# A change to a kernel

A Trainium2 kernel in raw Bass. Each change is traced through the code before it is run; then its result is given, and at the end why.

## The inputs

The reference program's inputs, by name, type and shape:

~~~text
x: float32 [256, 1024]
src: int32 [8192]
dst: int32 [8192]
L0_gnn_W_hh: float32 [2048, 1024]
L0_gnn_b_hh: float32 [1024]
L0_gnn_W_oo: float32 [2048, 1024]
L0_gnn_b_oo: float32 [1024]
L0_gnn_W_ho: float32 [2048, 1024]
L0_gnn_b_ho: float32 [1024]
L0_gnn_W_a: float32 [1024, 1]
L0_gnn_b_a: float32 [1]
L0_gnn_W_hn: float32 [2048, 1024]
L0_gnn_b_hn: float32 [1024]
L0_gnn_W_on: float32 [2048, 1024]
L0_gnn_b_on: float32 [1024]
L0_ffn_hasher_w: float32 [32, 1024]
L0_ffn_keys: float32 [256, 32]
L0_ffn_values_down: float32 [256, 1024, 32]
L0_ffn_values_up: float32 [256, 32, 1024]
L0_ffn_scale: float32 [1]
~~~

## The kernel

This version passes the check below. Parts that the changes do not touch are left out, as marked.

~~~python
from contextlib import ExitStack
import concourse.bass as bass
from concourse import mybir
from concourse.alu_op_type import AluOpType as ALU
# ... lines 5 to 10 stand in the diff
RMAX = bass.bass_isa.ReduceOp.max
P = 128
N = 256
NT = N // P
D = 1024
C = D // P
HALF = 512
NH = 64
PADN = N + 2 * NH
PADZ = N + NH
E = 8192
ET = E // P
FIRST_TILE = [0, 1, 6, ET]
BATCH = 2 * P
NB = E // BATCH
XP = 256
PD = 32
TOPK = 4
GX = 16
# ... lines 30 to 36 stand in the diff
def gnn_ffn(nc, x, src, dst, W_hh, b_hh, W_oo, b_oo, W_ho, b_ho, W_a, b_a, W_hn, b_hn, W_on, b_on,
            hasher_w, keys, values_down, values_up, scale, out):
    ctx = ExitStack()
    with ctx:
        def sb(name, shape, dt=F32, where=ctx):
            return where.enter_context(nc.sbuf_tensor(name, shape, dt))
        def sem(name):
            return ctx.enter_context(nc.semaphore(name))
        raw = sb("raw", [P, 2, UNIT])
        whi = sb("whi", [P, 2, UNIT], F32R)
        wlo = sb("wlo", [P, 2, UNIT], F32R)
        xt = sb("xt", [P, NT, D])
        nf = sb("nf", [P, NT, D])
        nT_hi = sb("nT_hi", [P, C, PADN], F32R)
        nT_lo = sb("nT_lo", [P, C, PADN], F32R)
        iota = sb("iota", [P, N])
# ... lines 53 to 55 left out
        sel = sb("sel", [5, 5, P])
        bias = sb("bias", [5, D])
        segmax = sb("segmax", [P, N])
        segall = sb("segall", [P, N])
# ... lines 60 to 70 stand in the diff
        stats = sb("stats", [P, NT, 2, 6])
        mv = sb("mv", [P, NT, 2])
        ln = sb("ln", [P, 6, NT])
        with ExitStack() as early:
            idx_rows = sb("idx_rows", [ET, 2, P], I32, early)
            idx_rowf = sb("idx_rowf", [ET, 2, P], F32, early)
            hash_w = sb("hash_w", [PD, D], F32, early)
            keys_n = sb("keys_n", [P, NT, PD], F32, early)
        with ExitStack() as edge:
            tab_hi = sb("tab_hi", [P, 4, D], F32R, edge)
            tab_lo = sb("tab_lo", [P, 4, D], F32R, edge)
            onehot = sb("onehot", [P, 2, 4, BATCH], F32R, edge)
# ... lines 83 to 85 left out
            pen = sb("pen", [P, N], F32, edge)
        with ExitStack() as late:
# ... lines 88 to 98 stand in the diff
        topi = sb("topi", [P, NT, 8], U32)
# ... lines 100 to 104 left out
        act_g = sb("act_g", [P, NT, GX * PD])
        gw = sb("gw", [P, NT, GX * PD])
        gT_hi = sb("gT_hi", [P, BLOCKS, N], F32R)
        gT_lo = sb("gT_lo", [P, BLOCKS, N], F32R)
        ps = ctx.enter_context(nc.psum_tensor("ps", [P, 8 * HALF], F32))
        def bank(b, n=1):
# ... lines 111 to 117 stand in the diff
        batch_loaded = [sem(f"batch_loaded{s}") for s in range(2)]
        loaded = [sem(f"loaded{s}") for s in range(2)]
        hi_ready = [sem(f"hi_ready{s}") for s in range(2)]
        lo_ready = [sem(f"lo_ready{s}") for s in range(2)]
        used = [sem(f"used{s}") for s in range(2)]
        consts = sem("consts")
        pool_chain = sem("pool_chain")
# ... lines 125 to 128 left out
        turned = sem("turned")
        turned_hi = sem("turned_hi")
# ... lines 131 to 139 stand in the diff
        gathered = sem("gathered")
# ... lines 141 to 144 left out
        peak_done = sem("peak_done")
# ... lines 146 to 153 stand in the diff
        pTn_ready = sem("pTn_ready")
        z_ready = sem("z_ready")
# ... lines 156 to 163 stand in the diff
        top_ready = sem("top_ready")
        tope_ready = sem("tope_ready")
        silu_ready = sem("silu_ready")
        gw_ready = sem("gw_ready")
# ... lines 168 to 175 stand in the diff
        unit_source = [rows(w, h, q) for w in (W_hh, W_oo, W_ho) for h in range(2) for q in range(2)]
        unit_source += [rows(w, h, q) for h in range(2) for w in (W_hn, W_on) for q in range(2)]
# ... lines 178 to 208 stand in the diff
                sp.dma_start(out_v[:, t, :], xt[:, t, :]).then_inc(stored, 16)
            sp.wait_ge(stored, 16 * NT)
        @block.gpsimd
        def _(pool):
# ... lines 213 to 217 left out
            nc.gpsimd.memset(ident[:], 0.0).then_inc(pool_chain, 1)
            nc.gpsimd.memset(sel[:], 1.0).then_inc(pool_chain, 1)
            pool.wait_ge(pool_chain, 2)
            constant(nc.gpsimd.affine_select(out=ident[:], in_=ident[:], compare_op=ALU.not_equal, fill=1.0,
                                             base=0, pattern=[[-1, P]], channel_multiplier=1))
            constant(nc.gpsimd.affine_select(out=sel[:], in_=sel[:], compare_op=ALU.is_equal, fill=0.0,
                                             base=0, pattern=[[-1, 5], [0, P]], channel_multiplier=1))
            for T in (nT_hi, nT_lo):
                for at in (0, 3 * NH):
                    constant(nc.gpsimd.memset(T[:, :, at:at + NH].bitcast(F32), 0.0))
            for col, part, base in ((0, 0, NH), (0, NH, 0), (1, 0, P), (1, NH, P + NH)):
                constant(nc.gpsimd.iota(node[part:part + NH, col:col + 1], pattern=[[0, 1]], base=base,
                                        channel_multiplier=1, allow_small_or_imprecise_dtypes=True))
            constant(nc.gpsimd.iota(iota[:], pattern=[[1, N]], base=0, channel_multiplier=0,
# ... lines 232 to 234 left out
            def load_batch(b, s):
                pool.dma_start(idx_b[:, s, 0, :], src[bass.ds(b * BATCH, BATCH)].partition_broadcast(P))\
                    .then_inc(batch_loaded[s], 16)
                pool.dma_start(idx_b[:, s, 1, :], dst[bass.ds(b * BATCH, BATCH)].partition_broadcast(P))\
# ... lines 239 to 241 left out
            with pool.Fori(1, NB // 2) as i:
# ... lines 243 to 245 left out
            pool.wait_ge(seg_done, ET)
            nc.gpsimd.partition_all_reduce(segall[:], segmax[:], P, RMAX).then_inc(segall_ready, 1)
# ... lines 248 to 263 stand in the diff
            act.dma_start(keys_n[:], keys.rearrange("(t p) w -> p t w", p=P)).then_inc(small_loaded, 16)
            for q, b in enumerate((b_hh, b_oo, b_ho, b_hn, b_on)):
                act.dma_start(bias[q:q + 1, :], b.rearrange("(a n) -> a n", a=1)).then_inc(small_loaded, 16)
# ... lines 267 to 269 left out
            def root(k):
# ... lines 271 to 300 stand in the diff
                table_hi(k, 0)
                hi(1, 2 * k + 1)
                hi(0, 2 * k + 2)
                table_hi(k, 1)
            hi(1, 6)
            hi(0, 7)
            hi(1, 7)
# ... lines 308 to 314 stand in the diff
            nc.scalar.activation(pT[:], bank(4, 2).rearrange("p (t n) -> p t n", t=NT)[:, :, 0:N], ACT.Copy)\
                .then_inc(pT_ready, 1)
            act.wait_ge(z_ready, 1)
            nc.scalar.activation(zT_hi[:, :, 0:NH], high_cn[:, :, 0:NH], ACT.Copy)
# ... lines 319 to 325 stand in the diff
            for t in range(NT):
                nc.scalar.activation(tope[:, t, 0:TOPK], tope[:, t, TOPK:2 * TOPK], ACT.Exp,
                                     accum_out=tsum[:, t, 0:1]).then_inc(tope_ready, 1)
# ... lines 329 to 335 stand in the diff
                act.wait_ge(gT_done, g + 1)
# ... lines 337 to 352 stand in the diff
            links = [0]
            def link(ins):
# ... lines 355 to 368 stand in the diff
                for t in range(NT):
                    last = nc.vector.bn_aggr(mv[:, t, :], stats[:, t, :, :].rearrange("p j s -> p (j s)"))
                link(last)
                nc.vector.tensor_scalar(ln[:, 0, :], mv[:, :, 1], EPS, None, ALU.add).then_inc(var_ready, 1)
                dve.wait_ge(root_ready, k + 1)
                link(nc.vector.reciprocal(ln[:, 2, :], ln[:, 1, :]))
                link(nc.vector.tensor_tensor(ln[:, 3, :], ln[:, 0, :], ln[:, 2, :], ALU.mult))
                link(nc.vector.tensor_tensor(ln[:, 4, :], ln[:, 3, :], ln[:, 1, :], ALU.add))
                link(nc.vector.tensor_scalar(ln[:, 3, :], ln[:, 4, :], 0.5, None, ALU.mult))
                link(nc.vector.reciprocal(ln[:, 5, :], ln[:, 3, :]))
                for t in range(NT):
# ... lines 380 to 406 stand in the diff
                    dve.wait_ge(gathered, 2 * b - 2)
                for a in range(2):
                    for j in range(2):
                        last = nc.vector.tensor_scalar(onehot[:, s, 2 * a + j, :], idx_b[:, s, a, :],
                                                       node[:, j:j + 1], None, ALU.is_equal)
                last.then_inc(onehot_ready, 1)
            def edge_tile(i, q):
                dve.wait_ge(gathered, i + 1)
                nc.vector.scalar_tensor_tensor(out=junk[:], in0=bank(2 * q, 2), scalar=0.0, in1=wa_b[:],
                                               op0=ALU.max, op1=ALU.mult,
                                               accum_out=logit[:, bass.ds(i, 1)]).then_inc(dot_done, 1)
                if not isinstance(i, int) or i:
                    dve.wait_ge(seg_done, i)
                nc.vector.tensor_scalar(pen[:], iota[:], idx_col[:, 1, bass.ds(i, 1)], NEVER,
                                        ALU.not_equal, ALU.mult).then_inc(pen_ready, 1)
                dve.wait_ge(pen_ready, i + 1)
                dve.wait_ge(dot_done, i + 1)
                nc.vector.scalar_tensor_tensor(out=segmax[:], in0=pen[:], scalar=logit[:, bass.ds(i, 1)],
                                               in1=segmax[:], op0=ALU.add, op1=ALU.max).then_inc(seg_done, 1)
# ... lines 426 to 430 left out
            for k in range(3):
                lo(1, 2 * k)
                lo(0, 2 * k + 1)
                table_lo(k, 0)
                lo(1, 2 * k + 1)
# ... lines 436 to 442 stand in the diff
            def loop_onehot(it, s):
                dve.wait_ge(batch_loaded[s], 32 * it + 128)
                dve.wait_ge(gathered, 4 * it + 2 * s + 10)
                for a in range(2):
                    for j in range(2):
                        last = nc.vector.tensor_scalar(onehot[:, s, 2 * a + j, :], idx_b[:, s, a, :],
                                                       node[:, j:j + 1], None, ALU.is_equal)
                last.then_inc(onehot_ready, 1)
# ... lines 451 to 463 stand in the diff
                                               in1=segall[:], op0=ALU.is_equal, op1=ALU.mult,
                                               accum_out=peak[:, bass.ds(i, 1)]).then_inc(peak_done, 1)
            for s in range(2):
                edge_peak(s, s)
            with dve.Fori(1, ET // 2) as i:
# ... lines 469 to 471 left out
            dve.wait_ge(peak_done, ET)
            link(nc.vector.tensor_scalar(peak[:], peak[:], ba_b[:, 0:1], None, ALU.add))
# ... lines 474 to 494 stand in the diff
            link(nc.vector.reciprocal(rden[:], rden[:]))
            for t in range(NT):
                last = nc.vector.tensor_tensor(pT[:, t, :], pT[:, t, :], rden[:], ALU.mult)
            last.then_inc(pTn_ready, 1)
            dve.wait_ge(zhi_ready, 1)
            nc.vector.tensor_tensor(zT_lo[:, :, 0:NH], high_cn[:, :, 0:NH], zT_hi[:, :, 0:NH].bitcast(F32),
                                    ALU.subtract)
            nc.vector.tensor_tensor(zT_lo[:, :, 2 * NH:PADZ], high_cn[:, :, NH:N],
# ... lines 503 to 510 stand in the diff
            last.then_inc(x2_ready, 1)
# ... lines 512 to 514 left out
            for t in range(NT):
# ... lines 516 to 524 stand in the diff
            link(nc.vector.tensor_copy(sim[:], bank(2).rearrange("p (t n) -> p t n", t=NT)))
            for t in range(NT):
                last = nc.vector.max(top[:, t, :], sim[:, t, :])
            link(last)
            for t in range(NT):
                nc.vector.tensor_scalar(tope[:, t, TOPK:2 * TOPK], top[:, t, 0:TOPK], top[:, t, 0:1], None,
                                        ALU.subtract)
# ... lines 532 to 534 left out
            link(nc.vector.tensor_copy(topf[:], topi[:]))
            dve.wait_ge(tope_ready, NT)
            link(nc.vector.reciprocal(tsum[:, :, 1], tsum[:, :, 0]))
            for t in range(NT):
                link(nc.vector.tensor_scalar(tope[:, t, 0:TOPK], tope[:, t, 0:TOPK], tsum[:, t, 1:2], None, ALU.mult))
                link(nc.vector.tensor_scalar(route[:, t, :], iota[:], topf[:, t, 0:1], tope[:, t, 0:1],
                                             ALU.is_equal, ALU.mult))
                for k in range(1, TOPK):
                    link(nc.vector.tensor_scalar(rtmp[:, t, :], iota[:], topf[:, t, k:k + 1], tope[:, t, k:k + 1],
                                                 ALU.is_equal, ALU.mult))
                    link(nc.vector.tensor_tensor(route[:, t, :], route[:, t, :], rtmp[:, t, :], ALU.add))
            def weigh(g):
                dve.wait_ge(silu_ready, g + 1)
                for t in range(NT):
                    w = route[:, t, bass.ds(g * GX, GX)].unsqueeze(2).to_broadcast([P, GX, PD])
                    last = nc.vector.tensor_tensor(gw[:, t, :].rearrange("p (n w) -> p n w", n=GX),
                                                   act_g[:, t, :].rearrange("p (n w) -> p n w", n=GX), w, ALU.mult)
                last.then_inc(gw_ready, 1)
            def gT_lo_part(g):
                dve.wait_ge(gThi_ready, g + 1)
                nc.vector.tensor_tensor(gT_lo[:].rearrange("p b n -> p (b n)"), bank(6, 2),
# ... lines 556 to 574 stand in the diff
        def _(pe):
            def transpose(o, i):
                k = i.shape[0]
                return nc.tensor.transpose(o, i, ident[0:k, 0:k])
            def turn(k):
                for t in range(NT):
                    pe.wait_ge(norm_ready, k * NT + t + 1)
# ... lines 582 to 588 stand in the diff
            pe.wait_ge(small_loaded, 16 * 8)
            for a in range(2):
                transpose(bank(0)[:, a * ET:(a + 1) * ET], idx_rowf[:, a, :])
            for c in range(C):
                transpose(bank(1)[:, c * PD:(c + 1) * PD], hash_w[:].rearrange("w (q c) -> w c q", c=C)[:, c, :])
# ... lines 594 to 600 stand in the diff
                nc.tensor.matmul(o, a_lo, b_hi, start=False, stop=False)
# ... lines 602 to 648 stand in the diff
                for half in range(2):
                    nc.tensor.matmul(bank(2 * t + half), sel_cols[:, first:first + P],
# ... lines 651 to 668 stand in the diff
            new_nodes(nT_hi, nT_lo, own, 13, True)
# ... lines 670 to 677 stand in the diff
                                                oh_dst[:, s, part, :], start=start and part == 0,
                                                stop=stop and part == 1)
                last.then_inc(paired, 1)
            pair(0, 0, start=True)
            pair(1, 1)
            with pe.Fori(1, ET // 2 - 1) as i:
                for s in range(2):
                    pair(2 * i + s, s)
            pair(ET - 2, 0)
            pair(ET - 1, 1, stop=True)
            pe.wait_ge(pT_ready, 1)
            for t in range(NT):
                last = nc.tensor.matmul(bank(6)[:, 0:N], ones[:], pT[:, t, :], start=t == 0, stop=t == NT - 1)
            last.then_inc(den_ready, 1)
            pe.wait_ge(pTn_ready, 1)
            for c in range(C):
                for t in range(NT):
                    last = nc.tensor.matmul(high_cn[:, c, :], nf[:, t, :].rearrange("p (q c) -> p c q", c=C)[:, c, :],
# ... lines 696 to 718 stand in the diff
                last = nc.tensor.matmul(bank(2)[:, t * N:(t + 1) * N], hT_sb[:, t * P:(t + 1) * P], keysT[:],
                                        start=True, stop=True)
            last.then_inc(sim_done, 1)
# ... lines 722 to 733 stand in the diff
                    for t in range(NT):
# ... lines 735 to 752 stand in the diff
                nc.tensor.matmul(bank(b), sel[0:1, 1, :], sel_cols[0:1, P:P + HALF], start=True, stop=False)
            with pe.Fori(1, NG) as g:
                pe.wait_ge(silu_ready, g)
# ... lines 756 to 762 stand in the diff
def kernel(**inputs):
# ... lines 764 to 773 left out
    out = nc.dram_tensor("out_0_dram", (N, D), _mybir.dt.float32, kind="ExternalOutput").ap()
# ... lines 775 to 777 left out
~~~

## The check

Each version is built for the chip and then run in the instruction-level simulator with its race detector on. The run must end, and the outputs must be finite and agree with the reference within bounds. A version can fail by a data race, a semaphore race, a deadlock, NaN or inf, wrong values, a read of memory that it has not written, or a refusal by the build. The simulator fills memory that was never written with NaN and refuses most reads of bytes that still belong to an earlier tile.

## Change 1, to the kernel above

~~~diff
--- before.py
+++ after.py
@@ -5,6 +5,7 @@
 F32 = mybir.dt.float32
 F32R = mybir.dt.float32r
 BF16 = mybir.dt.bfloat16
+F16 = mybir.dt.float16
 I32 = mybir.dt.int32
 U32 = mybir.dt.uint32
 ACT = mybir.ActivationFunctionType
@@ -30,7 +31,9 @@
 NG = XP // GX
 UNIT = 4096
 WUNITS = 20
+POOL_UNITS = [(0, 7), (1, 7), (0, 8)]
 SLOT_W = WUNITS // 2
+LAST = SLOT_W + NG
 EPS = 1e-5
 NEVER = -3.0e38
 BLOCKS = GX * PD // P
@@ -60,11 +63,11 @@
         logit = sb("logit", [P, ET])
         peak = sb("peak", [P, ET])
         ex = sb("ex", [P, ET])
-        ex_hi = sb("ex_hi", [P, ET], F32R)
+        ex_16 = sb("ex_16", [P, ET], F16)
+        ex_hi = sb("ex_hi", [P, ET])
         ex_lo = sb("ex_lo", [P, ET])
         idx_col = sb("idx_col", [P, 2, ET])
-        hash_hi = sb("hash_hi", [P, C, PD], F32R)
-        hash_lo = sb("hash_lo", [P, C, PD], F32R)
+        hashT = sb("hashT", [P, C, PD])
         keysT = sb("keysT", [PD, XP])
         scale_b = sb("scale_b", [P, 1])
         ba_b = sb("ba_b", [P, 1])
@@ -88,11 +91,11 @@
             zT_hi = sb("zT_hi", [P, C, PADZ], F32R, late)
             zT_lo = sb("zT_lo", [P, C, PADZ], F32R, late)
             junk2 = sb("junk2", [P, 2, N], F32, late)
-            oh_src = sb("oh_src", [P, 2, N], F32R, late)
-            oh_dst = sb("oh_dst", [P, 2, 2, N], F32R, late)
+            iota16 = sb("iota16", [P, N], F16, late)
+            oh_src = sb("oh_src", [P, 2, N], F16, late)
+            oh_dst = sb("oh_dst", [P, 2, 2, N], F16, late)
             pT = sb("pT", [P, NT, N], F32, late)
             rden = sb("rden", [P, N], F32, late)
-        h_sb = sb("h_sb", [P, NT, PD])
         hT_sb = sb("hT_sb", [PD, N])
         sim = sb("sim", [P, NT, XP])
         top = sb("top", [P, NT, 8])
@@ -111,7 +114,7 @@
             return ps[:, b * HALF:(b + n) * HALF]
         low_cn = bank(0, 4).rearrange("p (c n) -> p c n", c=C)
         high_cn = bank(4, 4).rearrange("p (c n) -> p c n", c=C)
-        x_loaded = sem("x_loaded")
+        x_loaded = [sem(f"x_loaded{t}") for t in range(NT)]
         idx_loaded = sem("idx_loaded")
         small_loaded = sem("small_loaded")
         edge_loaded = sem("edge_loaded")
@@ -131,9 +134,8 @@
         turned_lo = sem("turned_lo")
         idx_float = sem("idx_float")
         smallT = sem("smallT")
-        hash_ready = sem("hash_ready")
         small_ready = sem("small_ready")
-        biased = sem("biased")
+        table_done = sem("table_done")
         tabhi_ready = sem("tabhi_ready")
         tablo_ready = sem("tablo_ready")
         onehot_ready = sem("onehot_ready")
@@ -146,8 +148,7 @@
         diff_ready = sem("diff_ready")
         ex_ready = sem("ex_ready")
         exlo_ready = sem("exlo_ready")
-        ohsrc_ready = sem("ohsrc_ready")
-        ohdst_ready = sem("ohdst_ready")
+        oh_ready = sem("oh_ready")
         paired = sem("paired")
         pT_ready = sem("pT_ready")
         den_ready = sem("den_ready")
@@ -156,8 +157,6 @@
         zhi_ready = sem("zhi_ready")
         zlo_ready = sem("zlo_ready")
         x2_ready = sem("x2_ready")
-        h_done = sem("h_done")
-        h_copied = sem("h_copied")
         hT_done = sem("hT_done")
         hT_copied = sem("hT_copied")
         sim_done = sem("sim_done")
@@ -168,8 +167,11 @@
         gT_done = sem("gT_done")
         gThi_ready = sem("gThi_ready")
         gTlo_ready = sem("gTlo_ready")
+        summed = sem("summed")
         out_ready = sem("out_ready")
         stored = sem("stored")
+        def pair_of(i):
+            return i % 4 if i < FIRST_TILE[2] else (i - FIRST_TILE[2]) % 4
         def rows(w, half, quarter):
             v = w[half * D:(half + 1) * D, :].rearrange("(p c) n -> p c n", c=C)
             return v[:, 4 * quarter:4 * quarter + 4, :]
@@ -178,31 +180,38 @@
         down_v = values_down.rearrange("n (p c) w -> p n (c w)", c=C)
         up_v = values_up.rearrange("n w d -> (n w) d").rearrange("(b q) d -> q b d", q=P)
         raw_down = raw[:, 0, :].rearrange("p (n k) -> p n k", n=GX)
-        raw_up = raw[:, 1, :].rearrange("p (b d) -> p b d", b=BLOCKS)
+        raw_up = [raw[:, s, :].rearrange("p (b d) -> p b d", b=BLOCKS) for s in range(2)]
+        def half(t, s, j, down=False):
+            if down:
+                return t[:, s, :].rearrange("p (n k) -> p n k", n=GX)[:, :, j * 4 * PD:(j + 1) * 4 * PD]
+            return t[:, s, j * UNIT // 2:(j + 1) * UNIT // 2]
         def tokens(t3, c, t):
             return t3[:, c, NH:NH + P] if t == 0 else t3[:, c, 4 * NH:PADN]
-        def token_columns(k):
-            if k == 0:
-                return (NH, NH, NH), (2 * NH, 0, NH), (4 * NH, P, P)
-            return (NH, 0, P), (4 * NH, P, P)
+        def token_columns(k, t):
+            if t == 1:
+                return ((4 * NH, P, P),)
+            return ((NH, NH, NH), (2 * NH, 0, NH)) if k == 0 else ((2 * NH, 0, P),)
         block = ctx.enter_context(nc.Block())
         @block.sync
         def _(sp):
+            x_v = x.rearrange("(t p) n -> p t n", p=P)
+            for t in range(NT):
+                sp.dma_start(xt[:, t, :], x_v[:, t, :]).then_inc(x_loaded[t], 16)
             for u in range(WUNITS):
                 s, n = u % 2, u // 2
                 if n:
-                    sp.wait_ge(lo_ready[s], n)
+                    sp.wait_ge(lo_ready[s], 2 * n)
                 dst_ap = raw[:, s, :].rearrange("p (c n) -> p c n", c=4)
                 sp.dma_start(dst_ap, unit_source[u]).then_inc(loaded[s], 16)
-            sp.wait_ge(lo_ready[0], SLOT_W)
+            sp.wait_ge(lo_ready[0], 2 * SLOT_W)
             sp.dma_start(raw_down, down_v[:, 0:GX, :]).then_inc(loaded[0], 16)
             with sp.Fori(0, NG - 1) as g:
-                sp.wait_ge(lo_ready[0], SLOT_W + 1 + g)
+                sp.wait_ge(lo_ready[0], 2 * g + 2 * (SLOT_W + 1))
                 sp.dma_start(raw_down, down_v[:, bass.ds((g + 1) * GX, GX), :]).then_inc(loaded[0], 16)
-                sp.wait_ge(lo_ready[1], SLOT_W + g)
-                sp.dma_start(raw_up, up_v[:, bass.ds(g * BLOCKS, BLOCKS), :]).then_inc(loaded[1], 16)
-            sp.wait_ge(lo_ready[1], SLOT_W + NG - 1)
-            sp.dma_start(raw_up, up_v[:, (NG - 1) * BLOCKS:NG * BLOCKS, :]).then_inc(loaded[1], 16)
+                sp.wait_ge(lo_ready[1], 2 * g + 2 * SLOT_W)
+                sp.dma_start(raw_up[1], up_v[:, bass.ds(g * BLOCKS, BLOCKS), :]).then_inc(loaded[1], 16)
+            sp.wait_ge(lo_ready[0], 2 * LAST)
+            sp.dma_start(raw_up[0], up_v[:, (NG - 1) * BLOCKS:NG * BLOCKS, :]).then_inc(loaded[0], 16)
             out_v = out.rearrange("(t p) n -> p t n", p=P)
             for t in range(NT):
                 sp.wait_ge(out_ready, t + 1)
@@ -248,16 +257,14 @@
             pool.wait_ge(gathered, ET)
             nc.gpsimd.memset(zT_hi[:, :, NH:2 * NH].bitcast(F32), 0.0).then_inc(pool_chain, 1)
             nc.gpsimd.memset(zT_lo[:, :, NH:2 * NH].bitcast(F32), 0.0).then_inc(pool_chain, 1)
-            for i in range(ET):
-                if i >= 2:
-                    pool.wait_ge(paired, i - 1)
-                nc.gpsimd.tensor_scalar(oh_src[:, i % 2, :], iota[:], idx_col[:, 0, i:i + 1], None,
-                                        ALU.is_equal).then_inc(ohsrc_ready, 1)
+            nc.gpsimd.tensor_copy(iota16[:], iota[:]).then_inc(pool_chain, 1)
+            for s, n in POOL_UNITS:
+                for j in range(2):
+                    pool.wait_ge(hi_ready[s], 2 * n + j + 1)
+                    nc.gpsimd.tensor_tensor(half(wlo, s, j), half(raw, s, j), half(whi, s, j).bitcast(F32),
+                                            ALU.subtract).then_inc(lo_ready[s], 1)
         @block.scalar
         def _(act):
-            x_v = x.rearrange("(t p) n -> p t n", p=P)
-            for t in range(NT):
-                act.dma_start(xt[:, t, :], x_v[:, t, :]).then_inc(x_loaded, 16)
             act.dma_start(idx_rows[:, 0, :], src.rearrange("(t p) -> t p", p=P)).then_inc(idx_loaded, 16)
             act.dma_start(idx_rows[:, 1, :], dst.rearrange("(t p) -> t p", p=P)).then_inc(idx_loaded, 16)
             act.dma_start(hash_w[:], hasher_w).then_inc(small_loaded, 16)
@@ -271,30 +278,31 @@
                 act.wait_ge(var_ready, k + 1)
                 nc.scalar.activation(ln[:, 1, :], ln[:, 0, :], ACT.Sqrt).then_inc(root_ready, 1)
             def turn_hi(k):
-                act.wait_ge(turned, k + 1)
-                for to, at, w in token_columns(k):
-                    last = nc.scalar.activation(nT_hi[:, :, to:to + w], high_cn[:, :, at:at + w], ACT.Copy)
-                last.then_inc(turned_hi, 1)
-            def hi(s, n, first=False):
-                act.wait_ge(loaded[s], 16 * (n + 1))
-                if not first:
-                    act.wait_ge(used[s], n)
-                nc.scalar.activation(whi[:, s, :], raw[:, s, :], ACT.Copy).then_inc(hi_ready[s], 1)
+                for t in range(NT):
+                    act.wait_ge(turned, NT * k + t + 1)
+                    for to, at, w in token_columns(k, t):
+                        last = nc.scalar.activation(nT_hi[:, :, to:to + w], high_cn[:, :, at:at + w], ACT.Copy)
+                    last.then_inc(turned_hi, 1)
+            def hi(s, n, first=False, down=False):
+                act.wait_ge(loaded[s], 16 * n + 16)
+                for j in range(2):
+                    if not first:
+                        act.wait_ge(used[s], 2 * n + (j - 1))
+                    nc.scalar.activation(half(whi, s, j, down), half(raw, s, j, down), ACT.Copy)\
+                        .then_inc(hi_ready[s], 1)
             root(0)
             hi(0, 0, first=True)
             turn_hi(0)
-            act.wait_ge(smallT, 1)
-            nc.scalar.activation(hash_hi[:], bank(1)[:, 0:C * PD].rearrange("p (c w) -> p c w", c=C), ACT.Copy)\
-                .then_inc(hash_ready, 1)
             def table_hi(k, h):
-                if h == 0:
-                    act.wait_ge(used[1], 2 * k + 1)
-                else:
-                    act.wait_ge(biased, k + 1)
-                if k:
-                    act.wait_ge(gathered, FIRST_TILE[k])
-                nc.scalar.activation(tab_hi[:, 2 * h:2 * h + 2, :].rearrange("p t n -> p (t n)"),
-                                     bank(4 * h, 4), ACT.Copy).then_inc(tabhi_ready, 1)
+                for t in range(NT):
+                    if t == 0:
+                        act.wait_ge(table_done, 2 * k + h + 1)
+                    else:
+                        act.wait_ge(used[1], 4 * k + 2 * h + 2)
+                    if k:
+                        act.wait_ge(gathered, FIRST_TILE[k])
+                    nc.scalar.activation(tab_hi[:, 2 * h + t, :], bank(4 * h + 2 * t, 2), ACT.Copy)\
+                        .then_inc(tabhi_ready, 1)
             for k in range(3):
                 hi(1, 2 * k, first=k == 0)
                 hi(0, 2 * k + 1)
@@ -308,7 +316,7 @@
             act.wait_ge(diff_ready, 1)
             nc.scalar.activation(ex[:], peak[:], ACT.Exp).then_inc(ex_ready, 1)
             act.wait_ge(ex_ready, 1)
-            nc.scalar.activation(ex_hi[:], ex[:], ACT.Copy).then_inc(ex_ready, 1)
+            nc.scalar.activation(ex_16[:], ex[:], ACT.Copy).then_inc(ex_ready, 1)
             hi(0, 8)
             hi(1, 8)
             act.wait_ge(paired, ET)
@@ -319,7 +327,7 @@
             nc.scalar.activation(zT_hi[:, :, 2 * NH:PADZ], high_cn[:, :, NH:N], ACT.Copy).then_inc(zhi_ready, 1)
             hi(0, 9)
             hi(1, 9)
-            hi(0, SLOT_W)
+            hi(0, SLOT_W, down=True)
             root(1)
             turn_hi(1)
             act.wait_ge(top_ready, 1)
@@ -329,7 +337,7 @@
             d_cols = bank(4, 2)
             t_cols = bank(6, 2)
             def silu(g):
-                act.wait_ge(used[0], g + (SLOT_W + 1))
+                act.wait_ge(used[0], 2 * g + 2 * (SLOT_W + 1))
                 nc.scalar.activation(act_g[:].rearrange("p t n -> p (t n)"), d_cols, ACT.Silu)\
                     .then_inc(silu_ready, 1)
             def gT_hi_part(g):
@@ -337,16 +345,16 @@
                 nc.scalar.activation(gT_hi[:].rearrange("p b n -> p (b n)"), t_cols, ACT.Copy)\
                     .then_inc(gThi_ready, 1)
             silu(0)
-            hi(0, SLOT_W + 1)
+            hi(0, SLOT_W + 1, down=True)
             hi(1, SLOT_W)
             with act.Fori(1, NG - 1) as g:
                 gT_hi_part(g - 1)
                 silu(g)
-                hi(0, SLOT_W + 1 + g)
-                hi(1, SLOT_W + g)
+                hi(0, g + (SLOT_W + 1), down=True)
+                hi(1, g + SLOT_W)
             gT_hi_part(NG - 2)
             silu(NG - 1)
-            hi(1, SLOT_W + NG - 1)
+            hi(0, LAST)
             gT_hi_part(NG - 1)
         @block.vector
         def _(dve):
@@ -355,14 +363,16 @@
                 links[0] += 1
                 ins.then_inc(chain, 1)
                 dve.wait_ge(chain, links[0])
-            def lo(s, n):
-                dve.wait_ge(hi_ready[s], n + 1)
-                nc.vector.tensor_tensor(wlo[:, s, :], raw[:, s, :], whi[:, s, :].bitcast(F32), ALU.subtract)\
-                    .then_inc(lo_ready[s], 1)
+            def lo(s, n, down=False):
+                for j in range(2):
+                    dve.wait_ge(hi_ready[s], 2 * n + (j + 1))
+                    nc.vector.tensor_tensor(half(wlo, s, j, down), half(raw, s, j, down),
+                                            half(whi, s, j, down).bitcast(F32), ALU.subtract)\
+                        .then_inc(lo_ready[s], 1)
             def layer_norm(k):
                 for t in range(NT):
                     if k == 0:
-                        dve.wait_ge(x_loaded, 16 * NT)
+                        dve.wait_ge(x_loaded[t], 16)
                     for j in range(2):
                         last = nc.vector.bn_stats(stats[:, t, j, :], xt[:, t, j * HALF:(j + 1) * HALF])
                 link(last)
@@ -380,27 +390,27 @@
                     nc.vector.tensor_scalar(nf[:, t, :], xt[:, t, :], mv[:, t, 0:1], ln[:, 5, t:t + 1],
                                             ALU.subtract, ALU.mult).then_inc(norm_ready, 1)
             def turn_lo(k):
-                dve.wait_ge(turned_hi, k + 1)
-                for to, at, w in token_columns(k):
-                    last = nc.vector.tensor_tensor(nT_lo[:, :, to:to + w], high_cn[:, :, at:at + w],
-                                                   nT_hi[:, :, to:to + w].bitcast(F32), ALU.subtract)
-                last.then_inc(turned_lo, 1)
+                for t in range(NT):
+                    dve.wait_ge(turned_hi, NT * k + t + 1)
+                    for to, at, w in token_columns(k, t):
+                        last = nc.vector.tensor_tensor(nT_lo[:, :, to:to + w], high_cn[:, :, at:at + w],
+                                                       nT_hi[:, :, to:to + w].bitcast(F32), ALU.subtract)
+                    last.then_inc(turned_lo, 1)
             layer_norm(0)
             dve.wait_ge(idx_loaded, 32)
             nc.vector.tensor_copy(idx_rowf[:], idx_rows[:]).then_inc(idx_float, 1)
             turn_lo(0)
             lo(0, 0)
-            dve.wait_ge(hash_ready, 1)
-            nc.vector.tensor_tensor(hash_lo[:], bank(1)[:, 0:C * PD].rearrange("p (c w) -> p c w", c=C),
-                                    hash_hi[:].bitcast(F32), ALU.subtract)
+            dve.wait_ge(smallT, 1)
+            nc.vector.tensor_copy(hashT[:].rearrange("p c w -> p (c w)"), bank(1)[:, 0:C * PD])
             nc.vector.tensor_copy(idx_col[:].rearrange("p a t -> p (a t)"), bank(0)[:, 0:2 * ET])
             nc.vector.tensor_copy(keysT[:], bank(2)[0:PD, 0:XP]).then_inc(small_ready, 1)
             def table_lo(k, h):
-                dve.wait_ge(tabhi_ready, 2 * k + h + 1)
-                nc.vector.tensor_tensor(tab_lo[:, 2 * h:2 * h + 2, :].rearrange("p t n -> p (t n)"),
-                                        bank(4 * h, 4),
-                                        tab_hi[:, 2 * h:2 * h + 2, :].rearrange("p t n -> p (t n)").bitcast(F32),
-                                        ALU.subtract).then_inc(tablo_ready, 1)
+                for t in range(NT):
+                    dve.wait_ge(tabhi_ready, 4 * k + 2 * h + t + 1)
+                    nc.vector.tensor_tensor(tab_lo[:, 2 * h + t, :], bank(4 * h + 2 * t, 2),
+                                            tab_hi[:, 2 * h + t, :].bitcast(F32), ALU.subtract)\
+                        .then_inc(tablo_ready, 1)
             def make_onehot(b, s, free=True):
                 dve.wait_ge(batch_loaded[s], 32 * (b // 2 + 1))
                 if free:
@@ -436,7 +446,7 @@
                 lo(0, 2 * k + 2)
                 table_lo(k, 1)
                 for i in range(FIRST_TILE[k], min(FIRST_TILE[k + 1], 8)):
-                    edge_tile(i, i % 4)
+                    edge_tile(i, pair_of(i))
                     if i % 2 == 1:
                         make_onehot(i // 2 + 2, (i // 2) % 2)
             lo(1, 6)
@@ -451,13 +461,11 @@
             LOOPS = ET // 4 - 2
             with dve.Fori(0, LOOPS - 1) as it:
                 for j in range(4):
-                    edge_tile(4 * it + 8 + j, j)
+                    edge_tile(4 * it + 8 + j, pair_of(8 + j))
                     if j % 2 == 1:
                         loop_onehot(it, j // 2)
             for i in range(ET - 4, ET):
-                edge_tile(i, i % 4)
-            lo(0, 7)
-            lo(1, 7)
+                edge_tile(i, pair_of(i))
             dve.wait_ge(segall_ready, 1)
             def edge_peak(i, s):
                 nc.vector.scalar_tensor_tensor(out=junk2[:, s, :], in0=iota[:], scalar=idx_col[:, 1, bass.ds(i, 1)],
@@ -474,21 +482,21 @@
             link(nc.vector.tensor_scalar(logit[:], logit[:], ba_b[:, 0:1], None, ALU.add))
             nc.vector.tensor_tensor(peak[:], logit[:], peak[:], ALU.subtract).then_inc(diff_ready, 1)
             dve.wait_ge(ex_ready, 2)
-            link(nc.vector.tensor_tensor(ex_lo[:], ex[:], ex_hi[:].bitcast(F32), ALU.subtract))
-            def destinations(i, s):
+            link(nc.vector.tensor_copy(ex_hi[:], ex_16[:]))
+            link(nc.vector.tensor_tensor(ex_lo[:], ex[:], ex_hi[:], ALU.subtract))
+            dve.wait_ge(pool_chain, 5)
+            def onehot_rows(i, s):
+                nc.vector.tensor_scalar(oh_src[:, s, :], iota16[:], idx_col[:, 0, bass.ds(i, 1)], None, ALU.is_equal)
                 for part, e in enumerate((ex_hi, ex_lo)):
-                    e_col = e[:, bass.ds(i, 1)]
-                    last = nc.vector.tensor_scalar(oh_dst[:, s, part, :], iota[:], idx_col[:, 1, bass.ds(i, 1)],
-                                                   e_col.bitcast(F32) if part == 0 else e_col,
-                                                   ALU.is_equal, ALU.mult)
-                last.then_inc(ohdst_ready, 1)
-            lo(0, 8)
+                    last = nc.vector.tensor_scalar(oh_dst[:, s, part, :], iota16[:], idx_col[:, 1, bass.ds(i, 1)],
+                                                   e[:, bass.ds(i, 1)], ALU.is_equal, ALU.mult)
+                last.then_inc(oh_ready, 1)
             for s in range(2):
-                destinations(s, s)
+                onehot_rows(s, s)
             with dve.Fori(1, ET // 2) as i:
                 for s in range(2):
                     dve.wait_ge(paired, 2 * i - 1 + s)
-                    destinations(2 * i + s, s)
+                    onehot_rows(2 * i + s, s)
             lo(1, 8)
             dve.wait_ge(den_ready, 1)
             link(nc.vector.tensor_scalar(rden[:], bank(6)[:, 0:N], 1e-30, None, ALU.max))
@@ -503,8 +511,8 @@
                                     zT_hi[:, :, 2 * NH:PADZ].bitcast(F32), ALU.subtract).then_inc(zlo_ready, 1)
             lo(0, 9)
             lo(1, 9)
-            lo(0, SLOT_W)
-            dve.wait_ge(used[1], SLOT_W)
+            lo(0, SLOT_W, down=True)
+            dve.wait_ge(used[1], 2 * SLOT_W)
             for t in range(NT):
                 last = nc.vector.scalar_tensor_tensor(out=xt[:, t, :], in0=bank(2 * t, 2), scalar=0.0,
                                                       in1=xt[:, t, :], op0=ALU.max, op1=ALU.add)
@@ -516,9 +524,6 @@
                 last = nc.vector.tensor_tensor(xt[:, t, :], xt[:, t, :], nf[:, t, :], ALU.add)
             link(last)
             turn_lo(1)
-            dve.wait_ge(h_done, 1)
-            nc.vector.tensor_copy(h_sb[:], bank(0)[:, 0:NT * PD].rearrange("p (t w) -> p t w", t=NT))\
-                .then_inc(h_copied, 1)
             dve.wait_ge(hT_done, 1)
             nc.vector.tensor_copy(hT_sb[:], bank(1)[0:PD, 0:N]).then_inc(hT_copied, 1)
             dve.wait_ge(sim_done, 1)
@@ -556,19 +561,19 @@
                                         gT_hi[:].rearrange("p b n -> p (b n)").bitcast(F32), ALU.subtract)\
                     .then_inc(gTlo_ready, 1)
             weigh(0)
-            lo(0, SLOT_W + 1)
+            lo(0, SLOT_W + 1, down=True)
             lo(1, SLOT_W)
             with dve.Fori(1, NG - 1) as g:
                 gT_lo_part(g - 1)
                 weigh(g)
-                lo(0, SLOT_W + 1 + g)
-                lo(1, SLOT_W + g)
+                lo(0, g + (SLOT_W + 1), down=True)
+                lo(1, g + SLOT_W)
             gT_lo_part(NG - 2)
             weigh(NG - 1)
-            lo(1, SLOT_W + NG - 1)
+            lo(0, LAST)
             gT_lo_part(NG - 1)
-            dve.wait_ge(used[1], SLOT_W + NG)
-            for t in range(NT):
+            for t in range(NT):
+                dve.wait_ge(summed, t + 1)
                 nc.vector.scalar_tensor_tensor(out=xt[:, t, :], in0=bank(2 * t, 2), scalar=scale_b[:, 0:1],
                                                in1=xt[:, t, :], op0=ALU.mult, op1=ALU.add).then_inc(out_ready, 1)
         @block.tensor
@@ -582,7 +587,7 @@
                     for c in range(C):
                         last = transpose(high_cn[:, c, t * P:(t + 1) * P],
                                          nf[:, t, :].rearrange("p (q c) -> p c q", c=C)[:, c, :])
-                last.then_inc(turned, 1)
+                    last.then_inc(turned, 1)
             pe.wait_ge(consts, 13)
             turn(0)
             pe.wait_ge(idx_float, 1)
@@ -594,7 +599,7 @@
             for t in range(NT):
                 last = transpose(bank(2)[0:PD, t * P:(t + 1) * P], keys_n[:, t, :])
             last.then_inc(smallT, 1)
-            pe.wait_ge(turned_lo, 1)
+            pe.wait_ge(turned_lo, NT)
             pe.wait_ge(small_ready, 1)
             def three(o, a_hi, a_lo, b_hi, b_lo, start, stop):
                 nc.tensor.matmul(o, a_hi, b_hi, start=start, stop=False)
@@ -602,47 +607,52 @@
                 return nc.tensor.matmul(o, a_hi, b_lo, start=False, stop=stop)
             w_hi = [whi[:, s, :].rearrange("p (c n) -> p c n", c=4) for s in range(2)]
             w_lo = [wlo[:, s, :].rearrange("p (c n) -> p c n", c=4) for s in range(2)]
-            def gather(i, s, q):
+            def gather(q, s, odd, first=None):
                 for c in range(4):
-                    for half in range(2):
+                    if first is not None:
+                        pe.wait_ge(tablo_ready, 4 * first + c + 1)
+                    for h in range(2):
                         for part, tab in enumerate((tab_hi, tab_lo)):
-                            last = nc.tensor.matmul(bank(2 * q + half), onehot[:, s, c, (q % 2) * P:(q % 2 + 1) * P],
-                                                    tab[:, c, half * HALF:(half + 1) * HALF],
+                            last = nc.tensor.matmul(bank(2 * q + h), onehot[:, s, c, odd * P:(odd + 1) * P],
+                                                    tab[:, c, h * HALF:(h + 1) * HALF],
                                                     start=c == 0 and part == 0, stop=c == 3 and part == 1)
                 last.then_inc(gathered, 1)
+            def project(k, h):
+                if h == 1:
+                    for t in range(NT):
+                        for g in range(2):
+                            nc.tensor.matmul(bank(4 + 2 * t + g), sel[:, k, :], bias[:, g * HALF:(g + 1) * HALF],
+                                             start=True, stop=False)
+                for s in range(2):
+                    for cc in range(4):
+                        if cc % 2 == 0:
+                            pe.wait_ge(lo_ready[s], 2 * (2 * k + h) + cc // 2 + 1)
+                        c = 4 * s + cc
+                        for t in range(NT):
+                            for g in range(2):
+                                last = three(bank(4 * h + 2 * t + g), tokens(nT_hi, c, t), tokens(nT_lo, c, t),
+                                             w_hi[s][:, cc, g * HALF:(g + 1) * HALF],
+                                             w_lo[s][:, cc, g * HALF:(g + 1) * HALF],
+                                             start=h == 0 and c == 0, stop=c == C - 1)
+                            if c == C - 1 and t == 0:
+                                last.then_inc(table_done, 1)
+                        if cc % 2 == 1:
+                            last.then_inc(used[s], 1)
             for k in range(3):
                 if k:
                     pe.wait_ge(dot_done, FIRST_TILE[k])
-                with pe.Fori(0, 2) as h:
-                    for s in range(2):
-                        pe.wait_ge(lo_ready[s], h + (2 * k + 1))
-                        for cc in range(4):
-                            c = 4 * s + cc
-                            for t in range(NT):
-                                for half in range(2):
-                                    last = three(ps[:, bass.ds(h * 4 * HALF + (2 * t + half) * HALF, HALF)],
-                                                 tokens(nT_hi, c, t), tokens(nT_lo, c, t),
-                                                 w_hi[s][:, cc, half * HALF:(half + 1) * HALF],
-                                                 w_lo[s][:, cc, half * HALF:(half + 1) * HALF],
-                                                 start=c == 0, stop=c == C - 1)
-                        last.then_inc(used[s], 1)
-                for t in range(NT):
-                    for half in range(2):
-                        last = nc.tensor.matmul(bank(4 + 2 * t + half), sel[:, k, :],
-                                                bias[:, half * HALF:(half + 1) * HALF], start=False, stop=True,
-                                                skip_group_check=True)
-                last.then_inc(biased, 1)
+                project(k, 0)
+                project(k, 1)
                 for i in range(FIRST_TILE[k], min(FIRST_TILE[k + 1], 8)):
-                    pe.wait_ge(tablo_ready, 2 * k + 2)
                     pe.wait_ge(onehot_ready, i // 2 + 1)
                     if i >= 4:
                         pe.wait_ge(dot_done, i - 3)
-                    gather(i, (i // 2) % 2, i % 4)
+                    gather(pair_of(i), (i // 2) % 2, i % 2, first=k if i == FIRST_TILE[k] else None)
             with pe.Fori(0, ET // 4 - 2) as it:
                 for j in range(4):
                     pe.wait_ge(onehot_ready, 2 * it + 5 + j // 2)
                     pe.wait_ge(dot_done, 4 * it + 5 + j)
-                    gather(j, j // 2, j)
+                    gather(pair_of(8 + j), j // 2, j % 2)
             pe.wait_ge(dot_done, ET)
             sel_cols = sel[:].rearrange("q b n -> q (b n)")
             for t, first in enumerate((3 * P + NH, 4 * P)):
@@ -651,18 +661,19 @@
                                      bias[:, half * HALF:(half + 1) * HALF], start=True, stop=False)
             def new_nodes(aT_hi, aT_lo, columns, u, first_kind, stop=False):
                 s = u % 2
-                pe.wait_ge(lo_ready[s], u // 2 + 1)
                 for cc in range(4):
+                    if cc % 2 == 0:
+                        pe.wait_ge(lo_ready[s], 2 * (u // 2) + cc // 2 + 1)
                     c = 4 * s + cc
                     for t in range(1 if first_kind else NT):
                         at = columns[0] if first_kind else columns[1 + t]
-                        for half in range(2):
-                            last = three(bank(2 * t + half), aT_hi[:, c, at:at + P], aT_lo[:, c, at:at + P],
-                                         w_hi[s][:, cc, half * HALF:(half + 1) * HALF],
-                                         w_lo[s][:, cc, half * HALF:(half + 1) * HALF],
+                        for g in range(2):
+                            last = three(bank(2 * t + g), aT_hi[:, c, at:at + P], aT_lo[:, c, at:at + P],
+                                         w_hi[s][:, cc, g * HALF:(g + 1) * HALF],
+                                         w_lo[s][:, cc, g * HALF:(g + 1) * HALF],
                                          start=False, stop=stop and c == C - 1)
-                last.then_inc(used[s], 1)
-                return last
+                    if cc % 2 == 1:
+                        last.then_inc(used[s], 1)
             own = (2 * NH, 0, 4 * NH)
             messages = (0, NH, 3 * NH)
             new_nodes(nT_hi, nT_lo, own, 12, True)
@@ -670,8 +681,7 @@
             new_nodes(nT_hi, nT_lo, own, 14, False)
             new_nodes(nT_hi, nT_lo, own, 15, False)
             def pair(i, s, start=False, stop=False):
-                pe.wait_ge(ohsrc_ready, i + 1)
-                pe.wait_ge(ohdst_ready, i + 1)
+                pe.wait_ge(oh_ready, i + 1)
                 for t in range(NT):
                     for part in range(2):
                         last = nc.tensor.matmul(bank(4 + t)[:, 0:N], oh_src[:, s, t * P:(t + 1) * P],
@@ -696,23 +706,17 @@
                                             pT[:, t, :], start=t == 0, stop=t == NT - 1)
             last.then_inc(z_ready, 1)
             pe.wait_ge(zlo_ready, 1)
-            pe.wait_ge(pool_chain, 4)
+            pe.wait_ge(pool_chain, 5)
             new_nodes(zT_hi, zT_lo, messages, 16, True)
             new_nodes(zT_hi, zT_lo, messages, 17, True)
             new_nodes(zT_hi, zT_lo, messages, 18, False)
             new_nodes(zT_hi, zT_lo, messages, 19, False, stop=True)
             turn(1)
-            pe.wait_ge(turned_lo, 2)
-            for t in range(NT):
-                for c in range(C):
-                    for a, aT in enumerate((nT_hi, nT_lo)):
-                        for b, w in enumerate((hash_hi, hash_lo)):
-                            last = nc.tensor.matmul(bank(0)[:, t * PD:(t + 1) * PD], tokens(aT, c, t), w[:, c, :],
-                                                    start=c == 0 and a + b == 0, stop=c == C - 1 and a + b == 2)
-            last.then_inc(h_done, 1)
-            pe.wait_ge(h_copied, 1)
-            for t in range(NT):
-                last = transpose(bank(1)[0:PD, t * P:(t + 1) * P], h_sb[:, t, :])
+            pe.wait_ge(turned_lo, 2 * NT)
+            for c in range(C):
+                for part, aT in enumerate((nT_hi, nT_lo)):
+                    last = nc.tensor.matmul(bank(1)[0:PD, 0:N], hashT[:, c, :], aT[:, c, 2 * NH:PADN].bitcast(F32),
+                                            start=c == 0 and part == 0, stop=c == C - 1 and part == 1)
             last.then_inc(hT_done, 1)
             pe.wait_ge(hT_copied, 1)
             for t in range(NT):
@@ -722,12 +726,15 @@
             down_hi = whi[:, 0, :].rearrange("p (n c w) -> p c n w", n=GX, c=C)
             down_lo = wlo[:, 0, :].rearrange("p (n c w) -> p c n w", n=GX, c=C)
             def down(g):
-                pe.wait_ge(lo_ready[0], g + (SLOT_W + 1))
-                for t in range(NT):
-                    for c in range(C):
-                        last = three(bank(4 + t), tokens(nT_hi, c, t), tokens(nT_lo, c, t),
+                for c in range(C):
+                    if c % 4 == 0:
+                        pe.wait_ge(lo_ready[0], 2 * g + (2 * SLOT_W + c // 4 + 1))
+                    for t in range(NT):
+                        cols = slice((2 + 2 * t) * NH, (4 + 2 * t) * NH)
+                        last = three(bank(4 + t), nT_hi[:, c, cols], nT_lo[:, c, cols],
                                      down_hi[:, c, :, :], down_lo[:, c, :, :], start=c == 0, stop=c == C - 1)
-                last.then_inc(used[0], 1)
+                    if c % 4 == 3:
+                        last.then_inc(used[0], 1)
             def turn_group(g):
                 pe.wait_ge(gw_ready, g + 1)
                 for b in range(BLOCKS):
@@ -735,18 +742,21 @@
                         last = transpose(ps[:, 6 * HALF + b * N + t * P:6 * HALF + b * N + (t + 1) * P],
                                          gw[:, t, b * P:(b + 1) * P])
                 last.then_inc(gT_done, 1)
-            def up(g, stop=False):
-                pe.wait_ge(lo_ready[1], g + (SLOT_W + 1))
+            def up_block(s, b, t, stop=False):
+                for h in range(2):
+                    last = three(bank(2 * t + h), gT_hi[:, b, t * P:(t + 1) * P], gT_lo[:, b, t * P:(t + 1) * P],
+                                 w_hi[s][:, b, h * HALF:(h + 1) * HALF], w_lo[s][:, b, h * HALF:(h + 1) * HALF],
+                                 start=False, stop=stop)
+                return last
+            def up(g):
                 pe.wait_ge(gTlo_ready, g + 1)
                 for b in range(BLOCKS):
+                    if b % 2 == 0:
+                        pe.wait_ge(lo_ready[1], 2 * g + (2 * SLOT_W + b // 2 + 1))
                     for t in range(NT):
-                        for half in range(2):
-                            last = three(bank(2 * t + half), gT_hi[:, b, t * P:(t + 1) * P],
-                                         gT_lo[:, b, t * P:(t + 1) * P],
-                                         w_hi[1][:, b, half * HALF:(half + 1) * HALF],
-                                         w_lo[1][:, b, half * HALF:(half + 1) * HALF],
-                                         start=False, stop=stop and b == BLOCKS - 1)
-                last.then_inc(used[1], 1)
+                        last = up_block(1, b, t)
+                    if b % 2 == 1:
+                        last.then_inc(used[1], 1)
             down(0)
             turn_group(0)
             for b in range(4):
@@ -756,7 +766,12 @@
                 down(g)
                 up(g - 1)
                 turn_group(g)
-            up(NG - 1, stop=True)
+            pe.wait_ge(gTlo_ready, NG)
+            pe.wait_ge(lo_ready[0], 2 * LAST + 2)
+            for t in range(NT):
+                for b in range(BLOCKS):
+                    last = up_block(0, b, t, stop=b == BLOCKS - 1)
+                last.then_inc(summed, 1)
 _INS = ['x', 'src', 'dst', 'L0_gnn_W_hh', 'L0_gnn_b_hh', 'L0_gnn_W_oo', 'L0_gnn_b_oo', 'L0_gnn_W_ho', 'L0_gnn_b_ho',
         'L0_gnn_W_a', 'L0_gnn_b_a', 'L0_gnn_W_hn', 'L0_gnn_b_hn', 'L0_gnn_W_on', 'L0_gnn_b_on', 'L0_ffn_hasher_w',
         'L0_ffn_keys', 'L0_ffn_values_down', 'L0_ffn_values_up', 'L0_ffn_scale']
~~~

### Trace

1. Hunks in order.
 - Names: `F16`, `POOL_UNITS`, and `LAST = SLOT_W + NG` = 26.
 - Buffers: `ex_16`, `hashT`, `iota16` are new; `oh_src`/`oh_dst` become F16; `h_sb` is gone.
 - Semaphores: `x_loaded` is per tile, `table_done`, `oh_ready`, `summed` are new.
 - `half` splits a slot contiguously, or by strided columns with `down=True`.
 - SP loads x and counts `lo_ready` in halves; the last up group uses slot 0.
 - Pool copies `iota16` and makes three lo units.
 - ACT and DVE: `hi`, `lo`, `turn_hi`, `turn_lo`, `table_hi`, `table_lo` work in halves or tiles.
 - PE: `turn` signals per tile; `gather`, `project`, `new_nodes`, `down`, `up` wait and signal per half; the hash is one fp32 chain.

2. Space and aliasing. `late` holds zT_hi 10240 bytes, zT_lo 10240, junk2 2048, iota16 512, oh_src 1024, oh_dst 2048, pT 2048, rden 1024: 29184 bytes in all. `tab_hi` plus `tab_lo` is 32768, so if both groups start at one offset, `late` lies inside the tables. `pool.wait_ge(gathered, ET)` precedes the `iota16` copy, so the last table reads have ended. DVE reads it after `dve.wait_ge(pool_chain, 5)`: 2 + 2 + 1 increments. Closed.

3. Is `lo_ready` met by increments of two engines in either order? For slot 1, unit 7 (Pool) raises 14 to 16. Pool needs `hi_ready[1]` 15, hence the load of unit 7, hence SP's `sp.wait_ge(lo_ready[s], 2 * n)` = 14, which follows both DVE halves of unit 6. DVE's unit 8 needs that load's wait of 16, after both Pool halves. Slot 0, units 7, 8, 9 likewise pass SP waits 14, 16, 18. Ordered.

4. Is `wlo` overwritten early between equal layouts? For n = 7, half 0 waits `used` 13, half 1 waits 14. PE raises 12 to 13 after cc = 0, 1 of unit 6 and to 14 after cc = 2, 3. Each half is released exactly when its readers end. Closed for contiguous to contiguous.

5. Table copies. k = 0: `table_done` reaches 1 after banks 0 and 1 are complete, `used[1]` reaches 2 after banks 2 and 3. For k = 1 the first gather is i = 1, `pair_of(1)` = 1, so it starts writing bank 2 after `tablo_ready` 5 only. Does DVE still read banks 2 and 3 then? PE first ran `project(1, 1)`, which waits for `lo(1, 3)`; DVE issues that after both parts of `table_lo(1, 0)`, and its queue is strict FIFO. Closed. For k = 2 the first is pair 0, banks 0 and 1, which `tablo_ready` 9 covers.

6. Pair reuse. i = 8..11 use pairs 2, 3, 0, 1; i = 10 waits `dot_done` 7, which covers i = 6 on pair 0; i = 60 gives (60 − 6) % 4 = 2, the same as j = 0. Closed.

7. `turn(0)`: PE for t = 0 writes `high_cn[:, c, 0:128]` for c = 0..7. `high_cn` is banks 4 to 7, two c per bank. After t = 0, `last.then_inc(turned, 1)` now makes `turned` 1. PE then waits only `norm_ready` 2 and writes `high_cn[:, c, 128:256]`: the same four banks, same partitions, other columns.

8. What does ACT do meanwhile? `turn_hi(0)` for t = 0 waits `turned` ≥ NT*0 + 0 + 1 = 1 and reads `high_cn[:, :, 0:64]` and `[:, :, 64:128]`, banks 4 to 7. Does anything keep PE's t = 1 transposes away? PE waits neither `turned_hi` nor `turned_lo` until `pe.wait_ge(turned_lo, NT)`, after all transposes. ACT's earlier `hi(0, 0, first=True)` may delay it, but delay is not an order. The Trainium skill says a TensorE write and a ScalarE read of one bank and quadrant at once raise a collision, even on disjoint columns. Nothing orders these two.

9. The same holds one stage on: `turn_lo(0)` t = 0 waits `turned_hi` 1 and reads banks 4 to 7 while ACT's t = 1 `turn_hi` reads them. The skill counts read with read as a collision too. In `turn(1)` the pattern repeats. Before the change, one increment after both tiles closed it.

10. The switch of layout in slot 0. `hi(0, SLOT_W, down=True)`, n = 10, j = 0 waits `used[0]` ≥ 20 + (0 − 1) = 19. Unit 18 on PE (slot 0, n = 9) gives 19 after cc = 0, 1 and 20 after cc = 2, 3. Value 19 leaves cc = 2, 3 still reading `whi` columns 2048 to 4095.

11. What does ACT write? The down half 0 is, for n = 0..15, columns 256n to 256n + 127. From n = 8 on these are columns 2048 and up. Could another wait order it? `loaded[0]` 176 follows SP's `lo_ready[0]` 20, which says that lo exists, not that PE used it. ACT's `hi(1, 9)` waits `used[1]` 18, which is unit 17, earlier than unit 18. DVE's `wlo` half 0 waits only `hi_ready` 21, so it has the same gap. So ACT writes `whi` bytes that PE may still read: a second unordered pair.

12. The reverse switch: `hi(0, LAST)` waits 51 for its first half, but ACT's `silu(NG - 1)` before it waits `used[0]` 30 + 22 = 52. Closed there. Inside the loop, down to down, half j is c = 4j to 4j + 3 and `used` rises at c % 4 == 3: consistent.

13. Legality and values. The F16 matmuls have both operands F16 and fp32 PSUM; `iota16` holds integers up to 255 exactly. The hash chain is F32 on both sides, output 32 × 256, within a bank. Pool's subtraction touches SBUF only. Progress: Pool's waits on `hi_ready[0]` 15, `hi_ready[1]` 15 and `hi_ready[0]` 17 depend on ACT, and PE runs 14, 15 before the pairs; no cycle appears.

14. Weighing. Steps 8 to 9 and 10 to 11 are each unordered accesses. The bank conflict in `turn(0)` is met first in the program; the slot-0 overwrite comes late but needs no bank rule at all. Both are data races, and no deadlock, refusal or earlier semaphore race was found. The forecast is a data race.

Verdict before the run: it fails with a data race (chance of passing: 5 in 100).

### Result

The version failed with a data race.

~~~text
PsumBankConflict: PSUM bank conflict (core 0): Activation READ(ps) and the earlier PE WRITE(ps) both use PSUM bank 4, partitions 0-31, and nothing orders them: the earlier instruction is PE instruction #10 and engine Activation is only synchronized with PE instructions through #8.
Prior Instruction I-1101 :  PE Matmult out=[dt.float32@ps_set+2432:[[4096, 128], [1, 128]]] in=[dt.float32@ident_set:[[128, 128], [1, 128]], dt.float32@nf_set+1025:[[2048, 128], [8, 128]]] start_tensor_calc=True stop_tensor_calc=True is_transpose=True tile_size=(128, 128) tile_position=(0, 0) 
Current Instruction I-234 : ACT Activation wait:S[turned]>=1 out=[dt.float32r@nT_hi_set+64:[[3072, 128], [384, 8], [1, 64]]] in=[dt.float32@ps_set+2112:[[4096, 128], [256, 8], [1, 64]], 0, 1, 0] func=ActivationFunctionType.Copy 
~~~

## Trying a fix

Steps 7 and 8 found it: PE #10 writes tile 1 at `ps` 2432 while ACT, synchronized through #8, reads 2112 in bank 4. A repair needs separate banks per tile, which also closes step 9. The unordered `whi` overwrite of steps 10 and 11 needs `used[0]` 20.

~~~diff
--- before.py
+++ after.py
@@ -115,4 +115,5 @@
         low_cn = bank(0, 4).rearrange("p (c n) -> p c n", c=C)
         high_cn = bank(4, 4).rearrange("p (c n) -> p c n", c=C)
+        turn_cn = [bank(4 + 2 * t, 2).rearrange("p (c n) -> p c n", c=C) for t in range(NT)]
         x_loaded = [sem(f"x_loaded{t}") for t in range(NT)]
         idx_loaded = sem("idx_loaded")
@@ -190,5 +191,5 @@
         def token_columns(k, t):
             if t == 1:
-                return ((4 * NH, P, P),)
+                return ((4 * NH, 0, P),)
             return ((NH, NH, NH), (2 * NH, 0, NH)) if k == 0 else ((2 * NH, 0, P),)
         block = ctx.enter_context(nc.Block())
@@ -282,5 +283,5 @@
                     act.wait_ge(turned, NT * k + t + 1)
                     for to, at, w in token_columns(k, t):
-                        last = nc.scalar.activation(nT_hi[:, :, to:to + w], high_cn[:, :, at:at + w], ACT.Copy)
+                        last = nc.scalar.activation(nT_hi[:, :, to:to + w], turn_cn[t][:, :, at:at + w], ACT.Copy)
                     last.then_inc(turned_hi, 1)
             def hi(s, n, first=False, down=False):
@@ -328,4 +329,5 @@
             hi(0, 9)
             hi(1, 9)
+            act.wait_ge(used[0], 2 * SLOT_W)
             hi(0, SLOT_W, down=True)
             root(1)
@@ -394,5 +396,5 @@
                     dve.wait_ge(turned_hi, NT * k + t + 1)
                     for to, at, w in token_columns(k, t):
-                        last = nc.vector.tensor_tensor(nT_lo[:, :, to:to + w], high_cn[:, :, at:at + w],
+                        last = nc.vector.tensor_tensor(nT_lo[:, :, to:to + w], turn_cn[t][:, :, at:at + w],
                                                        nT_hi[:, :, to:to + w].bitcast(F32), ALU.subtract)
                     last.then_inc(turned_lo, 1)
@@ -586,5 +588,5 @@
                     pe.wait_ge(norm_ready, k * NT + t + 1)
                     for c in range(C):
-                        last = transpose(high_cn[:, c, t * P:(t + 1) * P],
+                        last = transpose(turn_cn[t][:, c, :],
                                          nf[:, t, :].rearrange("p (q c) -> p c q", c=C)[:, c, :])
                     last.then_inc(turned, 1)
~~~

Tile 0 now uses banks 4 and 5, tile 1 banks 6 and 7, in `turn`, `turn_hi` and `turn_lo`, so the per-tile counts suffice. Both copies read tile 1 from column 0. The wait for 20 is met by unit 18, whose inputs ACT has already released, so no cycle forms. The remaining risk is a fault hidden behind the early stop, in the two-engine `lo_ready` counts or the F16 path. A pass is likelier than not. Chance of passing: 76 in 100.

The patched version passed the check.

The run confirms that bank-separated tiles let the per-tile counts stand; the patched version was not run on a chip. The added `used[0]` wait cures a gap that no run showed or tested alone, and gives up starting down half 0 during unit 18's last two chunks. "A repair needs separate banks per tile" is too strong: waiting for both tiles in `turn_hi` and `turn_lo` would also order them, without the early start.

## Why change 1 failed

The PSUM page of the Trainium skill decides it: engines are kept apart by bank and quadrant, and disjoint columns do not help. Before the change, one `turned` increment after both tiles protected the copy.

On a chip, overlap would be harmful: the skill page measured a collision error and wrong read data for a TensorE write against a ScalarE read, disjoint columns included.

The trace in hindsight. A line of step 1's summary is wrong: `gather` does not wait and signal per half. It waits for one table part per c, on the first tile of each k only, and signals `gathered` once per tile. Nothing rests on that line. Steps 7 and 8 decided it and hold.

Step 9's ACT and DVE reads on shared banks were not reached by the failing run; the patched version separates them with the same `turn_cn`.

Steps 10 and 11 recount correctly, but the failing run stopped before that place. In the patched version `act.wait_ge(used[0], 2 * SLOT_W)` asks for 20 ahead of both halves. It also orders the `wlo` write of step 11, since DVE's `lo` follows `hi_ready`. Step 2 rests on an assumed common start offset.

To carry over. When one completion signal for a PSUM region is split per tile, check that the tiles lie in different banks or different 32-partition quadrants, not merely different columns, before letting a reader start on the first while TensorE writes the second. When a buffer's halves change layout between uses, check the release count against the columns actually overwritten.
